# Macaron transformer block: expert feed-forward, attention, expert feed-forward in fp32

A Trainium2 kernel in raw Bass, and a series of changes to it. Each change is traced through the code, then its result is given.

The kernel keeps 2048 tokens in `X` and runs a feed-forward stage, an attention stage and a second feed-forward stage. A feed-forward stage routes each token to two of 16 experts through `xslots` and `yslots` in HBM, while two shared experts run beside it. `run_experts` takes 48 slot tiles in rounds of four, with the expert of each slot tile read from `tile_expert`. `attention` runs 8 key heads with 4 chunks each; the weights are split into high and low parts, and the output projection of one chunk runs inside the next chunk. Each engine has its own instruction stream, and inside a block counting semaphores order the streams against one another and the reuse of SBUF and PSUM buffers between engines.

## The inputs

The reference program's inputs, by name, type and shape:

~~~text
L0_attn_hidden_states: float32 [8, 256, 512]
L0_attn_Wq: float32 [4096, 512]
L0_attn_Wk: float32 [1024, 512]
L0_attn_Wv: float32 [1024, 512]
L0_attn_Wo: float32 [512, 4096]
L0_ffn_router_w: float32 [512, 16]
L0_ffn_router_b: float32 [16]
L0_ffn_router_bias: float32 [16]
L0_ffn_ew1: float32 [16, 512, 128]
L0_ffn_eb1: float32 [16, 128]
L0_ffn_ew2: float32 [16, 512, 128]
L0_ffn_eb2: float32 [16, 128]
L0_ffn_ew3: float32 [16, 128, 512]
L0_ffn_eb3: float32 [16, 512]
L0_ffn_sw1: float32 [512, 256]
L0_ffn_sb1: float32 [256]
L0_ffn_sw2: float32 [512, 256]
L0_ffn_sb2: float32 [256]
L0_ffn_sw3: float32 [256, 512]
L0_ffn_sb3: float32 [512]
~~~

## The kernel

This version passes the check below. Parts that the changes do not touch are left out, as marked.

~~~python
from contextlib import ExitStack
import concourse.bass as bass
from concourse import mybir
F32 = mybir.dt.float32
F32R = mybir.dt.float32r
ACT = mybir.ActivationFunctionType
ALU = mybir.AluOpType
AX_X = mybir.AxisListType.X
P = 128
BATCH, SEQ, DIM = 8, 256, 512
TOKENS = BATCH * SEQ
TILES = TOKENS // P
KT = DIM // P
CHUNK = 512
CHUNKS = TOKENS // CHUNK
CT = CHUNK // P
EXPERTS, INTER, GROUPS_R = 16, 128, 4
SLICES = EXPERTS + 2
W_UP, W_DOWN = KT * INTER, DIM
W_SLICE = 2 * W_UP + W_DOWN
RAW_SLICE = W_SLICE + 2
HEADS, KV, HD = 32, 8, 128
QPK = HEADS // KV
W_QKV = (QPK + 2) * DIM
W_O = QPK * DIM
EPS = 1e-5
RING = 4
SLOT_TILES = -(-(2 * TILES + EXPERTS - 1) // RING) * RING
TRI_AT = 3 * P + 2 * SEQ
BIG = 1e30
PARTS = ((0, 0), (0, 1), (1, 0))
def bc(ap, shape):
    return ap.unsqueeze(len(shape) - 1).to_broadcast(list(shape))
class Semaphores:
    def __init__(self, nc, ctx, tag):
        self.nc, self.ctx, self.tag, self.all = nc, ctx, tag, []
    def __call__(self, name):
        self.all.append(self.ctx.enter_context(self.nc.semaphore(name + self.tag)))
        return self.all[-1]
    def clear(self):
        with self.nc.Block() as block:
            @block.gpsimd
            def _(pool):
                for s in self.all:
                    pool.sem_clear(s)
def each(eng, count, body):
    body(0)
    with eng.Fori(1, count) as i:
        body(i)
def normalise(nc, ctx, sem, tag, X, XT, ident, work, moments, start, router_w=None, logits=None,
# ... lines 51 to 54 left out
    stats = ctx.enter_context(nc.sbuf_tensor(f"stats{tag}", [P, TILES, 6], F32))
    std = ctx.enter_context(nc.sbuf_tensor(f"std{tag}", [P, TILES], F32))
    eps = ctx.enter_context(nc.sbuf_tensor(f"eps{tag}", [P, 1], F32))
# ... lines 58 to 61 left out
    with ExitStack() as inner:
        bank = [inner.enter_context(nc.psum_tensor(f"turn{i}{tag}", [P, KT, P], F32)) for i in range(CT)]
        if router_w is not None:
            logit_rows = [inner.enter_context(nc.psum_tensor(f"logit_rows{i}{tag}", [P, CHUNK], F32)) for i in range(2)]
        block = inner.enter_context(nc.Block())
        def is_first(c):
            return isinstance(c, int) and c == 0
# ... lines 69 to 81 left out
            def low_parts(c):
                for b in range(CT):
                    cols = bass.ds((c * CT + b) * P, P)
                    dve.wait_ge(high_ready, c * CT + b + 1)
                    dve.tensor_tensor(XT[1][:, :, cols], bank[b][:], XT[0][:, :, cols].bitcast(F32),
                                      ALU.subtract).then_inc(low_ready, 1)
# ... lines 88 to 101 left out
            def _(pool):
                pool.memset(zeros[0][:], 0.0).then_inc(zeros[1], 1)
        @block.scalar
        def _(act):
# ... lines 106 to 108 left out
            def copy_rows(c, half):
                act.wait_ge(rows_done, c + 1)
                act.activation(rows[0:EXPERTS, bass.ds(c * CHUNK, CHUNK)], logit_rows[half][0:EXPERTS, :], ACT.Copy).then_inc(rows_copied, 1)
            def four_tiles(c):
                for b in range(CT):
                    t = c * CT + b
                    act.wait_ge(turned, t + 1)
                    act.activation(XT[0][:, :, bass.ds(t * P, P)], bank[b][:], ACT.Copy).then_inc(high_ready, 1)
            for c in range(CHUNKS):
                four_tiles(c)
# ... lines 119 to 125 left out
        def _(pe):
            def route(c, half):
                pe.wait_ge(high_ready, (c + 1) * CT)
                if c >= 2:
                    pe.wait_ge(rows_copied, c - 1)
                for k in range(KT):
                    last = pe.matmul(logit_rows[half][0:EXPERTS, :], router_w[:, k, :], XT[0][:, k, c * CHUNK:(c + 1) * CHUNK],
                                     start=(k == 0), stop=(k == KT - 1))
                last.then_inc(rows_done, 1)
            def four_tiles(c):
                for b in range(CT):
                    t = c * CT + b
                    pe.wait_ge(xn_ready, t + 1)
                    if not is_first(c):
                        pe.wait_ge(low_ready if split else high_ready, t - CT + 1)
                    for k in range(KT):
                        last = pe.transpose(bank[b][:, k, :], xn[:, b, k * P:(k + 1) * P], ident[:])
                    last.then_inc(turned, 1)
# ... lines 144 to 147 left out
            else:
# ... lines 149 to 154 left out
                route(CHUNKS - 1, 1)
                pe.wait_ge(rows_copied, CHUNKS)
                for t in range(TILES):
                    pe.transpose(logits[:, t * EXPERTS:(t + 1) * EXPERTS], rows[0:EXPERTS, t * P:(t + 1) * P],
                                 ident[0:EXPERTS, 0:EXPERTS])
def shared_expert(nc, ctx, inner, sem, tag, first_chunk, X, XT, picks, ident, weights):
    w, b, b3, w_in = weights
    def bank(name):
        return inner.enter_context(nc.psum_tensor(name + tag, [P, CHUNK], F32))
    up1, up2, y = [bank(f"up1_{j}_{first_chunk}") for j in range(2)], bank(f"up2_{first_chunk}"), [bank(f"y{t}_{first_chunk}") for t in range(CT)]
    gates, silu, prod = (ctx.enter_context(nc.sbuf_tensor(f"{x}_{first_chunk}{tag}", [P, 2, CHUNK], F32)) for x in ("gates", "silu", "prod"))
    gates_ones, gates_turned, gates_copied, up1_done, up2_done, silu_done, lin_done, prod_done, y_done, y_added = (
        sem(f"{x}_{first_chunk}") for x in
        "gates_ones gates_turned gates_copied up1_done up2_done silu_done lin_done prod_done y_done y_added".split())
    def up(pe, i, j):
        s, at_token = 2 * i + j, (first_chunk + i) * CHUNK
        pe.wait_ge(w_in, 48)
        if i:
            pe.wait_ge(silu_done, s - 1)
        for out, at, done in ((up1[j], 0, up1_done), (up2, W_UP, up2_done)):
            if out is up2 and s:
                pe.wait_ge(lin_done, s)
            for k in range(KT):
                last = pe.matmul(out[:], w[:, j, at + k * P:at + (k + 1) * P], XT[:, k, at_token:at_token + CHUNK],
                                 start=(k == 0), stop=(k == KT - 1))
            last.then_inc(done, 1)
    def turn_gates(pe, i, out):
        if i:
            pe.wait_ge(gates_copied, i)
        for t in range(CT):
            last = pe.transpose(out[0:EXPERTS, t * P:(t + 1) * P], picks[:, (first_chunk + i) * CT + t, :], ident[:])
        last.then_inc(gates_turned, 1)
    def copy_gates(dve, i, turned):
        if i == 0:
            dve.memset(gates[0:EXPERTS + 1, :, :], 1.0).then_inc(gates_ones, 1)
            dve.wait_ge(gates_ones, 1)
        dve.wait_ge(gates_turned, i + 1)
        dve.tensor_copy(gates[0:EXPERTS, i, :], turned[0:EXPERTS, :]).then_inc(gates_copied, 1)
# ... lines 193 to 203 left out
    def products(pool, i):
        for j in range(2):
            s = 2 * i + j
            pool.wait_ge(silu_done, s + 1)
            pool.wait_ge(lin_done, s + 1)
            pool.tensor_tensor(prod[:, j, :], silu[:, j, :], prod[:, j, :], ALU.mult).then_inc(prod_done, 1)
    def down(pe, i):
        if i:
            pe.wait_ge(y_added, i * CT)
        pe.wait_ge(gates_copied, i + 1)
        for t in range(CT):
            pe.matmul(y[t][:], gates[0:EXPERTS + 1, i, t * P:(t + 1) * P], b3[0:EXPERTS + 1, :], start=True, stop=False)
            for j in range(2):
                pe.wait_ge(prod_done, 2 * i + j + 1)
                last = pe.matmul(y[t][:], prod[:, j, t * P:(t + 1) * P], w[:, j, 2 * W_UP:W_SLICE], start=False, stop=(j == 1))
            last.then_inc(y_done, 1)
    def add(dve, i):
        for t in range(CT):
            at = (first_chunk + i) * CT + t
            dve.wait_ge(y_done, i * CT + t + 1)
            dve.scalar_tensor_tensor(X[:, at, :], y[t][:], 0.5, X[:, at, :], ALU.mult, ALU.add).then_inc(y_added, 1)
    return up, turn_gates, copy_gates, hidden, products, down, add, y_added
def route_and_share(nc, ctx, sem, pool_sem, tag, X, XT, moments, logits, rows, tri, tile_index, ident, weights, routed, picks, xslots, filled):
# ... lines 227 to 232 left out
    def sb(name, shape, dt=F32):
        return ctx.enter_context(nc.sbuf_tensor(name + tag, shape, dt))
# ... lines 235 to 252 left out
    with ExitStack() as inner:
# ... lines 254 to 257 left out
        def _(dve):
            done = [0]
            def link(ins):
                done[0] += 1
                ins.then_inc(step, 1)
                dve.wait_ge(step, done[0])
            def first_max(values, marks, candidate, idx, shape):
                link(dve.tensor_reduce(m1[:], values, AX_X, ALU.max))
                link(dve.tensor_tensor(candidate, values, bc(m1[:], shape), ALU.is_equal))
                link(dve.tensor_tensor(candidate, candidate, idx, ALU.mult))
                link(dve.tensor_reduce(low[:], candidate, AX_X, ALU.min))
                link(dve.tensor_tensor(marks, candidate, bc(low[:], shape), ALU.is_equal))
# ... lines 270 to 314 left out
            link(dve.tensor_reduce(owner[:], before, AX_X, ALU.add))
            dve.tensor_scalar(tile_expert[:], owner[:], EXPERTS - 1.0, None, ALU.min).then_inc(routed_ready, 1)
            copy_gates(dve, 0, logits)
            copy_gates(dve, 1, logits)
            def rows_again(c):
                for t in range(c * CT, (c + 1) * CT):
                    if t >= RING:
                        dve.wait_ge(sent[t % RING], 32 * (t // RING))
                    dve.tensor_scalar(xn[:, t % RING, :], X[:, t, :], mean_var[:, t, 0:1], rstd[:, t:t + 1],
                                      ALU.subtract, ALU.mult).then_inc(xn_ready, 1)
                dve.wait_ge(xn_ready, (c + 1) * CT)
# ... lines 326 to 332 left out
        def _(pool):
            def send(c):
                for t in range(c * CT, (c + 1) * CT):
                    pool.wait_ge(routed_ready, 2)
                    pool.wait_ge(xn_ready, t + 1)
                    for k in range(2):
                        pool.indirect_dma_start(xslots, bass.IndirectOffsetOnAxis(ap=pos[:, k, t:t + 1], axis=0),
                                                xn[:, t % RING, :], None).then_inc(sent[t % RING], 16)
            products(pool, 0)
            pool.wait_ge(filled, 32)
# ... lines 343 to 350 left out
        def _(act):
            act.wait_ge(shifted, 1)
            act.activation(ex[:], lg[:], ACT.Exp).then_inc(exped, 1)
            shared_hidden(act, 0)
            shared_hidden(act, 1)
# ... lines 356 to 375 left out
def run_experts(nc, ctx, sem, pool_sem, tag, ident, W, w_in, b12, b12_in, b12_dram, tile_expert, xslots, yslots):
    def sb(name, shape, dt=F32):
        return ctx.enter_context(nc.sbuf_tensor(name + tag, shape, dt))
# ... lines 379 to 384 left out
    with ExitStack() as inner:
        def bank(name, width):
            return [inner.enter_context(nc.psum_tensor(f"{name}{i}{tag}", [P, CHUNK], F32))[:, 0:width] for i in range(2)]
        xt_bank = [b.rearrange("p (k n) -> p k n", k=KT) for b in bank("xtb", DIM)]
        up_bank, ht_bank, y_bank = bank("upb", 2 * INTER), bank("htb", P), bank("yb", DIM)
        block = inner.enter_context(nc.Block())
        def rounds(eng, step):
            def body(i):
                for r in range(RING):
                    step(i * RING + r, r)
            each(eng, SLOT_TILES // RING, body)
        @block.sync
        def _(sp):
            def step(j, r):
                if not (isinstance(j, int) and j < RING):
                    sp.wait_ge(turned, j - RING + 1)
                sp.dma_start(xg[:, r, :], xslots[bass.ds(j * P, P), :]).then_inc(x_in[r], 16)
                if isinstance(j, int) and j == RING - 1:
                    sp.dma_start(b12[:], b12_dram.partition_broadcast(P)).then_inc(b12_in, 16)
            rounds(sp, step)
        @block.gpsimd
        def _(pool):
            def step(j, r):
                pool.wait_ge(y_copied, j + 1)
                pool.dma_start(yslots[bass.ds(j * P, P), :], yo[:, r, :]).then_inc(y_out[r], 16)
            rounds(pool, step)
            for r in range(RING):
                pool.wait_ge(y_out[r], 16 * (SLOT_TILES // RING))
        @block.tensor
        def _(pe):
            def turn(j, r):
                pe.wait_ge(x_in[r], 16 * (j // RING + 1) if isinstance(j, int) else 16 * (j // RING) + 16)
                if not (isinstance(j, int) and j < 2):
                    pe.wait_ge(xt_copied, j - 1)
                for k in range(KT):
                    last = pe.transpose(xt_bank[r % 2][:, k, :], xg[:, r, k * P:(k + 1) * P], ident[:])
                last.then_inc(turned, 1)
            def owner_of(j):
                return pe.value_load(tile_expert[0:1, bass.ds(j, 1)], min_val=0, max_val=EXPERTS - 1)
            def up(j, b, e, ks):
                pe.wait_ge(xt_copied, j + 1)
                if not (isinstance(j, int) and j < 2):
                    pe.wait_ge(biased, j - 1)
                for k in ks:
                    last = pe.matmul(up_bank[b], xgt[:, b, k, :], W[:, e, 2 * k * INTER:2 * (k + 1) * INTER],
                                     start=(k == 0), stop=(k == KT - 1))
                if ks[-1] == KT - 1:
                    last.then_inc(upped, 1)
            def turn_hidden(j, b):
                pe.wait_ge(multiplied, j + 1)
                if not (isinstance(j, int) and j < 2):
                    pe.wait_ge(h_copied, j - 1)
                pe.transpose(ht_bank[b], h[:, b, :], ident[:]).then_inc(h_turned, 1)
            def down(j, b, e):
                pe.wait_ge(h_copied, j + 1)
                if not (isinstance(j, int) and j < 2):
                    pe.wait_ge(y_copied, j - 1)
                pe.matmul(y_bank[b], ht[:, b, :], W[:, e, 2 * W_UP:W_SLICE], start=True, stop=True).then_inc(downed, 1)
            first, second = range(KT // 2), range(KT // 2, KT)
            def body(i):
                back = 0 if isinstance(i, int) else -2
                _, loaded = nc.values_load_multi_w_load_instructions(
                    tile_expert[0:1, bass.ds(i * RING + back, RING - 1 - back)], engines=(mybir.EngineType.PE,), min_val=0, max_val=EXPERTS - 1)
                owner = dict(zip(range(back, RING - 1), loaded))
                for r in range(RING):
                    j = i * RING + r
                    turn(j, r)
                    if r - 1 >= back:
                        up(j - 1, (r + 1) % 2, owner[r - 1], first)
                    if r - 2 >= back:
                        turn_hidden(j - 2, r % 2)
                    if r - 1 >= back:
                        up(j - 1, (r + 1) % 2, owner[r - 1], second)
                    if r - 2 >= back:
                        down(j - 2, r % 2, owner[r - 2])
            pe.wait_ge(w_in, 16 * EXPERTS)
            each(pe, SLOT_TILES // RING, body)
            e1, e2 = owner_of(SLOT_TILES - 1), owner_of(SLOT_TILES - 2)
            up(SLOT_TILES - 1, 1, e1, first)
            turn_hidden(SLOT_TILES - 2, 0)
            up(SLOT_TILES - 1, 1, e1, second)
            down(SLOT_TILES - 2, 0, e2)
            turn_hidden(SLOT_TILES - 1, 1)
            down(SLOT_TILES - 1, 1, e1)
        @block.scalar
        def _(act):
            def silu_of(j, b):
                act.wait_ge(biased, j + 1)
                if not (isinstance(j, int) and j < 2):
                    act.wait_ge(multiplied, j - 1)
                act.activation(silu[:, b, :], act_in[:, b, 0:INTER], ACT.Silu).then_inc(silued, 1)
            def copy_out(j, r):
                act.wait_ge(downed, j + 1)
                if not (isinstance(j, int) and j < RING):
                    act.wait_ge(y_out[r], 16 * (j // RING))
                act.activation(yo[:, r, :], y_bank[r % 2], ACT.Copy).then_inc(y_copied, 1)
            def step(j, r):
                act.wait_ge(turned, j + 1)
                if not (isinstance(j, int) and j < 2):
                    act.wait_ge(upped, j - 1)
                act.activation(xgt[:, r % 2, :, :], xt_bank[r % 2], ACT.Copy).then_inc(xt_copied, 1)
                if not (isinstance(j, int) and j < 1):
                    silu_of(j - 1, (r + 1) % 2)
                if not (isinstance(j, int) and j < 2):
                    copy_out(j - 2, (r - 2) % RING)
# ... lines 490 to 494 left out
        def _(dve):
# ... lines 496 to 506 left out
            def copy_turned(j, b):
                dve.wait_ge(h_turned, j + 1)
                if not (isinstance(j, int) and j < 2):
                    dve.wait_ge(downed, j - 1)
                dve.tensor_copy(ht[:, b, :], ht_bank[b]).then_inc(h_copied, 1)
            def step(j, r):
                if not (isinstance(j, int) and j < 2):
                    copy_turned(j - 2, r % 2)
                if not (isinstance(j, int) and j < 1):
                    hidden(j - 1, (r + 1) % 2)
# ... lines 517 to 521 left out
def combine(nc, ctx, sem, pool_sem, tag, X, XT, picks, ident, weights, load_shared, pos, half_gate, yslots, out_dram):
    got = ctx.enter_context(nc.sbuf_tensor("got" + tag, [P, RING, 2, DIM], F32))
    landed = [pool_sem(f"landed{i}_") for i in range(RING)]
    first_added, added, stored = sem("first_added"), sem("both_added"), sem("stored")
    with ExitStack() as inner:
        turned = inner.enter_context(nc.psum_tensor("turned" + tag, [P, CHUNK], F32))
# ... lines 528 to 531 left out
        def _(pool):
            def fetch(c):
                for t in range(c * CT, (c + 1) * CT):
                    if t >= RING:
                        pool.wait_ge(added, t - RING + 1)
                    for k in range(2):
                        pool.indirect_dma_start(got[:, t % RING, k, :], None, yslots,
                                                bass.IndirectOffsetOnAxis(ap=pos[:, k, t:t + 1], axis=0)).then_inc(landed[t % RING], 16)
            fetch(0)
            fetch(1)
# ... lines 542 to 546 left out
        def _(act):
            shared_hidden(act, 0)
            shared_hidden(act, 1)
        @block.tensor
        def _(pe):
            turn_gates(pe, 0, turned)
            turn_gates(pe, 1, turned)
            up(pe, 0, 0)
            up(pe, 0, 1)
            down(pe, 0)
            up(pe, 1, 0)
            up(pe, 1, 1)
            down(pe, 1)
        @block.vector
        def _(dve):
            def add(t, k, done):
                dve.scalar_tensor_tensor(X[:, t, :], got[:, t % RING, k, :], half_gate[:, k, t:t + 1], X[:, t, :],
                                         ALU.mult, ALU.add).then_inc(done, 1)
            def add_experts(c):
                for t in range(c * CT, (c + 1) * CT):
                    dve.wait_ge(landed[t % RING], 32 * (t // RING + 1))
                    add(t, 0, first_added)
                    dve.wait_ge(first_added, t + 1)
                    add(t, 1, added)
            copy_gates(dve, 0, turned)
            copy_gates(dve, 1, turned)
            for c in range(3):
                add_experts(c)
            dve.wait_ge(added, 3 * CT)
            add_shared(dve, 0)
            add_experts(3)
            dve.wait_ge(added, 4 * CT)
            add_shared(dve, 1)
        @block.sync
        def _(sp):
            load_shared(sp)
            if out_dram is not None:
                for t in range(TILES):
                    sp.wait_ge(added, t + 1)
                    if t >= 2 * CT:
                        sp.wait_ge(y_added, t - 2 * CT + 1)
                    sp.dma_start(out_dram[:, t, :], X[:, t, :]).then_inc(stored, 16)
                sp.wait_ge(stored, 16 * TILES)
def attention(nc, ctx, sem, X, XT, ident, a_dram, loads, loaded):
    def sb(name, shape, dt=F32):
        return ctx.enter_context(nc.sbuf_tensor(name, shape, dt))
# ... lines 593 to 601 left out
    raw_qkv_in, raw_o_in, consts_in = loaded
    names = ("qkv_high qkv_low o_high o_low proj_done swap_done rope_mul rope_sin rope_add "
             "vt_copied v_turned_back v_copied scored masked max_done sub_done exp_done sum_done inv_done p_ready "
             "p_turned pt_copied pv_done oh_done ol_done wo_done added").split()
    s = {name: sem("a_" + name) for name in names}
    (qkv_high, qkv_low, o_high, o_low, proj_done, swap_done, rope_mul, rope_sin, rope_add,
     vt_copied, v_back, v_copied, scored, masked, max_done, sub_done, exp_done, sum_done, inv_done, p_ready,
     p_turned, pt_copied, pv_done, oh_done, ol_done, wo_done, added) = [s[x] for x in names]
    ROPES, PROJ = QPK + 1, QPK + 2
    NCH = KV * CHUNKS
    scale = float(HD) ** -0.5
    H = HD // 2
    with ExitStack() as inner:
        def bank(name, shape):
            return inner.enter_context(nc.psum_tensor(name, shape, F32))
# ... lines 617 to 621 left out
        def mix_bank(u):
            return (pv if u % 2 == 0 else proj[1])[:]
        def turn_bank(u):
            return (score[0] if u == 3 else turn)[:]
        block = inner.enter_context(nc.Block())
        @block.sync
        def _(sp):
            with sp.Fori(1, KV) as g:
                sp.wait_ge(qkv_low, PROJ * g)
                sp.dma_start(raw_qkv[:], a_dram[g, :, 0:W_QKV]).then_inc(raw_qkv_in, 16)
                sp.wait_ge(o_low, QPK * g)
                sp.dma_start(raw_o[:], a_dram[g, :, W_QKV:W_QKV + W_O]).then_inc(raw_o_in, 16)
        @block.tensor
        def _(pe):
            def project(n, g, c, i):
                pe.wait_ge(qkv_low, PROJ * g + i + 1)
                if i == 1:
                    pe.wait_ge(vt_copied, n)
                    pe.wait_ge(ol_done, CT * n)
                else:
                    pe.wait_ge(rope_mul, ROPES * n + max(i - 1, 0))
                for k in range(KT):
                    for m, (a, b) in enumerate(PARTS):
                        last = pe.matmul(proj[i % 2][:], Wqkv[a][:, i * DIM + k * P:i * DIM + (k + 1) * P],
                                         XT[b][:, k, bass.ds(c * CHUNK, CHUNK)],
                                         start=(k == 0 and m == 0), stop=(k == KT - 1 and m == 2))
                last.then_inc(proj_done, 1)
            def out_proj(n, g, t, heads=range(QPK)):
                if heads[0] == 0:
                    pe.wait_ge(o_low, QPK * g + QPK)
                    pe.wait_ge(ol_done, CT * n + t + 1)
                    pe.wait_ge(added, CT * n + max(t - 1, 0))
                for h in heads:
                    for m, (a, b) in enumerate(PARTS):
                        last = pe.matmul(yo[t % 2][:], heads_out[a][:, h, t * P:(t + 1) * P], Wo[b][:, h * DIM:(h + 1) * DIM],
                                         start=(h == 0 and m == 0), stop=(h == QPK - 1 and m == 2))
                if heads[-1] == QPK - 1:
                    last.then_inc(wo_done, 1)
            def turn_v(n):
                pe.wait_ge(vt_copied, n + 1)
                pe.wait_ge(pt_copied, CT * n)
                for t in range(CT):
                    last = pe.transpose(turn[:, t, :], v_turned[:, t * P:(t + 1) * P], ident[:])
                last.then_inc(v_back, 1)
            def scores(n, u):
                pe.wait_ge(rope_add, ROPES * (n + 1))
                pe.wait_ge(masked, CT * n + max(u - 1, 0))
                key_tile = u ^ 1
                for h in range(QPK):
                    last = pe.matmul(score[u % 2][:, h, :], qk[:, 1 + h, u * P:(u + 1) * P],
                                     qk[:, 0, key_tile * P:(key_tile + 1) * P], start=True, stop=True)
                last.then_inc(scored, 1)
            def turn_probs(n, u):
                pe.wait_ge(p_ready, CT * n + u + 1)
                if u == 0:
                    pe.wait_ge(v_copied, n + 1)
                elif u == 3:
                    pe.wait_ge(masked, CT * n + 3)
                else:
                    pe.wait_ge(pt_copied, CT * n + u)
                for h in range(QPK):
                    last = pe.transpose(turn_bank(u)[:, h, :], probs[:, u % 2, h, :], ident[:])
                last.then_inc(p_turned, 1)
            def mix(n, u):
                pe.wait_ge(pt_copied, CT * n + u + 1)
                pe.wait_ge(ol_done, CT * n + max(u - 1, 0))
                pe.matmul(mix_bank(u), v[:, u ^ 1, :], probs_t[:, u % 2, :],
                          start=True, stop=True).then_inc(pv_done, 1)
            def chunk(n, g, c, before):
                for i in range(PROJ):
                    project(n, g, c, i)
                if before:
                    out_proj(*before, 0)
                turn_v(n)
                scores(n, 0)
                scores(n, 1)
                if before:
                    out_proj(*before, 1)
                scores(n, 2)
                scores(n, 3)
                if before:
                    out_proj(*before, 2, [0])
                turn_probs(n, 0)
                if before:
                    out_proj(*before, 2, [1, 2])
                turn_probs(n, 1)
                if before:
                    out_proj(*before, 2, [3])
                mix(n, 0)
                mix(n, 1)
                if before:
                    out_proj(*before, 3)
                turn_probs(n, 2)
                turn_probs(n, 3)
                mix(n, 2)
                mix(n, 3)
            chunk(0, 0, 0, None)
            with pe.Fori(1, NCH) as n:
                chunk(n, n // CHUNKS, n % CHUNKS, (n - 1, (n - 1) // CHUNKS))
            for t in range(CT):
                out_proj(NCH - 1, KV - 1, t)
        def by_head(eng, body, split_qkv, split_o):
            for i in range(PROJ):
                split_qkv(0, i)
            def head(g, last):
                body(g * CHUNKS, lambda i: None)
                body(g * CHUNKS + 1, lambda i: split_o(g, i) if i < QPK else None)
                body(g * CHUNKS + 2, lambda i: None)
                body(g * CHUNKS + 3, lambda i: None if last else split_qkv(g + 1, i))
            each(eng, KV - 1, lambda g: head(g, False))
            head(KV - 1, True)
        @block.scalar
        def _(act):
            def split_qkv(g, i):
                act.wait_ge(raw_qkv_in, 16 * (g + 1))
                if not (isinstance(g, int) and g == 0):
                    act.wait_ge(proj_done, PROJ * CHUNKS * g - PROJ + i + 1)
                act.activation(Wqkv[0][:, i * DIM:(i + 1) * DIM], raw_qkv[:, i * DIM:(i + 1) * DIM], ACT.Copy).then_inc(qkv_high, 1)
            def split_o(g, h):
                act.wait_ge(raw_o_in, 16 * (g + 1))
                act.wait_ge(wo_done, CHUNKS * CT * g)
                act.activation(Wo[0][:, h * DIM:(h + 1) * DIM], raw_o[:, h * DIM:(h + 1) * DIM], ACT.Copy).then_inc(o_high, 1)
            def body(n, between):
                for r in range(ROPES):
                    act.wait_ge(proj_done, PROJ * n + r + 1)
                    act.wait_ge(rope_add, ROPES * n + max(r - 1, 0))
                    act.activation(swapped[0:H, r % 2, :], proj[r % 2][H:HD, :], ACT.Copy)
                    act.activation(swapped[H:HD, r % 2, :], proj[r % 2][0:H, :], ACT.Copy).then_inc(swap_done, 1)
                    between(r)
                act.wait_ge(proj_done, PROJ * (n + 1))
                act.wait_ge(v_back, n)
                act.activation(v_turned[:], proj[1][:], ACT.Copy).then_inc(vt_copied, 1)
                between(ROPES)
                act.wait_ge(v_back, n + 1)
                act.wait_ge(pv_done, CT * n)
                act.activation(v[:], turn[:], ACT.Copy).then_inc(v_copied, 1)
                def exp(u):
                    act.wait_ge(sub_done, CT * n + u + 1)
                    act.activation(probs[:, u % 2, :, :], probs[:, u % 2, :, :], ACT.Exp, scale=scale).then_inc(exp_done, 1)
                def copy_turned(u):
                    act.wait_ge(p_turned, CT * n + u + 1)
                    act.wait_ge(pv_done, CT * n + max(u - 1, 0))
                    act.activation(probs_t[:, u % 2, :], turn_bank(u).rearrange("p h q -> p (h q)"), ACT.Copy).then_inc(pt_copied, 1)
                def high(u):
                    act.wait_ge(pv_done, CT * n + u + 1)
                    act.activation(heads_out[0][:, :, u * P:(u + 1) * P], mix_bank(u).rearrange("p (h q) -> p h q", h=QPK), ACT.Copy).then_inc(oh_done, 1)
                exp(0)
                exp(1)
                copy_turned(0)
                copy_turned(1)
                exp(2)
                high(0)
                exp(3)
                high(1)
                copy_turned(2)
                copy_turned(3)
                high(2)
                high(3)
            by_head(act, body, split_qkv, split_o)
        @block.gpsimd
        def _(pool):
            def split_qkv(g, i):
                pool.wait_ge(qkv_high, PROJ * g + i + 1)
                cols = slice(i * DIM, (i + 1) * DIM)
                pool.tensor_tensor(Wqkv[1][:, cols], raw_qkv[:, cols], Wqkv[0][:, cols].bitcast(F32), ALU.subtract).then_inc(qkv_low, 1)
            def split_o(g, h):
                pool.wait_ge(o_high, QPK * g + h + 1)
                cols = slice(h * DIM, (h + 1) * DIM)
                pool.tensor_tensor(Wo[1][:, cols], raw_o[:, cols], Wo[0][:, cols].bitcast(F32), ALU.subtract).then_inc(o_low, 1)
            def body(n, between):
                for r in range(ROPES):
                    pool.wait_ge(swap_done, ROPES * n + r + 1)
                    part = swapped[:, r % 2, :].rearrange("p (b s) -> p b s", s=SEQ)
                    pool.tensor_tensor(part, part, rotary[:, 1, :].unsqueeze(1).to_broadcast([P, CHUNK // SEQ, SEQ]),
                                       ALU.mult).then_inc(rope_sin, 1)
                    between(r)
                between(ROPES)
                def subtract(u):
                    pool.wait_ge(max_done, CT * n + u + 1)
                    pool.tensor_tensor(probs[:, u % 2, :, :], probs[:, u % 2, :, :], bc(row_max[:, u % 2, :], (P, QPK, P)),
                                       ALU.subtract).then_inc(sub_done, 1)
                def divide(u):
                    pool.wait_ge(inv_done, CT * n + u + 1)
                    pool.tensor_tensor(probs[:, u % 2, :, :], probs[:, u % 2, :, :], bc(row_inv[:, u % 2, :], (P, QPK, P)),
                                       ALU.mult).then_inc(p_ready, 1)
                subtract(0)
                subtract(1)
                divide(0)
                divide(1)
                subtract(2)
                subtract(3)
                divide(2)
                divide(3)
            pool.wait_ge(consts_in, 32)
            by_head(pool, body, split_qkv, split_o)
        @block.vector
        def _(dve):
            def multiply(n, r):
                dve.wait_ge(swap_done, ROPES * n + r + 1)
                dve.wait_ge(rope_add, ROPES * n + max(r - 1, 0))
                dve.tensor_tensor(straight[:, r % 2, :].rearrange("p (b s) -> p b s", s=SEQ),
                                  proj[r % 2][:].rearrange("p (b s) -> p b s", s=SEQ),
                                  rotary[:, 0, :].unsqueeze(1).to_broadcast([P, CHUNK // SEQ, SEQ]), ALU.mult).then_inc(rope_mul, 1)
            def add_halves(n, r):
                dve.wait_ge(rope_sin, ROPES * n + r + 1)
                dve.wait_ge(rope_mul, ROPES * n + r + 1)
                dve.wait_ge(scored, CT * n)
                dve.tensor_tensor(qk[:, r, :], straight[:, r % 2, :], swapped[:, r % 2, :], ALU.add).then_inc(rope_add, 1)
            def mask_and_max(n, u):
                dve.wait_ge(scored, CT * n + u + 1)
                dve.wait_ge(p_turned, CT * n + max(u - 1, 0))
                dve.tensor_tensor(probs[:, u % 2, :, :], score[u % 2][:],
                                  masks[:, u % 2, :].unsqueeze(1).to_broadcast([P, QPK, P]), ALU.add).then_inc(masked, 1)
                dve.wait_ge(masked, CT * n + u + 1)
                dve.wait_ge(sub_done, CT * n + max(u - 1, 0))
                dve.tensor_reduce(row_max[:, u % 2, :], probs[:, u % 2, :, :], AX_X, ALU.max).then_inc(max_done, 1)
            def inverse_sum(n, u):
                dve.wait_ge(exp_done, CT * n + u + 1)
                dve.tensor_reduce(row_sum[:, u % 2, :], probs[:, u % 2, :, :], AX_X, ALU.add).then_inc(sum_done, 1)
                dve.wait_ge(sum_done, CT * n + u + 1)
                dve.wait_ge(p_ready, CT * n + max(u - 1, 0))
                dve.reciprocal(row_inv[:, u % 2, :], row_sum[:, u % 2, :]).then_inc(inv_done, 1)
            def low(n, u):
                dve.wait_ge(oh_done, CT * n + u + 1)
                dve.tensor_tensor(heads_out[1][:, :, u * P:(u + 1) * P], mix_bank(u).rearrange("p (h q) -> p h q", h=QPK),
                                  heads_out[0][:, :, u * P:(u + 1) * P].bitcast(F32), ALU.subtract).then_inc(ol_done, 1)
            def add_out(n, c, t):
                dve.wait_ge(wo_done, CT * n + t + 1)
                dve.tensor_tensor(X[:, c * CT + t, :], yo[t % 2][:], X[:, c * CT + t, :], ALU.add).then_inc(added, 1)
            def chunk(n, before):
                for r in range(ROPES):
# ... lines 853 to 856 left out
                if before:
                    add_out(*before, 0)
                mask_and_max(n, 0)
                mask_and_max(n, 1)
                inverse_sum(n, 0)
                inverse_sum(n, 1)
                if before:
                    add_out(*before, 1)
                mask_and_max(n, 2)
                mask_and_max(n, 3)
                inverse_sum(n, 2)
                low(n, 0)
                inverse_sum(n, 3)
                if before:
                    add_out(*before, 2)
                low(n, 1)
                if before:
                    add_out(*before, 3)
                low(n, 2)
                low(n, 3)
            dve.wait_ge(consts_in, 32)
            chunk(0, None)
            with dve.Fori(1, NCH) as n:
                chunk(n, (n - 1, (n - 1) % CHUNKS))
            for t in range(CT):
                add_out(NCH - 1, CHUNKS - 1, t)
def macaron_block(nc, x, w_ffn, b12_dram, b3_dram, router_dram, rows_dram, w_attn, consts_dram, out):
    x_v = x.rearrange("(t p) d -> p t d", p=P)
    out_v = out.rearrange("(t p) d -> p t d", p=P)
    xslots = nc.dram_tensor("xslots", [SLOT_TILES * P, DIM], F32, kind="Internal").ap()
    yslots = nc.dram_tensor("yslots", [SLOT_TILES * P, DIM], F32, kind="Internal").ap()
    with ExitStack() as ctx:
        def sb(name, shape, dt=F32):
            return ctx.enter_context(nc.sbuf_tensor(name, shape, dt))
        X = sb("X", [P, TILES, DIM])
        ident = sb("ident", [P, P])
        filled = ctx.enter_context(nc.semaphore("filled"))
        x_in = [ctx.enter_context(nc.semaphore(f"x_in{c}")) for c in range(CHUNKS)]
        ident_in = ctx.enter_context(nc.semaphore("ident_in"))
        def ffn(tag, first, last):
            with ExitStack() as own:
                sem = Semaphores(nc, own, tag)
                pool_sem = Semaphores(nc, ctx, tag)
                def sb(name, shape, dt=F32, ctx=own):
                    return ctx.enter_context(nc.sbuf_tensor(name + tag, shape, dt))
                XT = sb("xt", [P, KT, TOKENS])
                W = sb("w_experts", [P, EXPERTS, W_SLICE])
# ... lines 904 to 909 left out
                def shared_weights(ctx, which):
                    w, b, b3 = sb(f"shared_w{which}", [P, 2, W_SLICE], ctx=ctx), sb(f"shared_b{which}", [P, 2, 2], ctx=ctx), sb(f"b3_{which}", [P, DIM], ctx=ctx)
                    arrived = shared_in[which]
                    def load(sp):
                        sp.dma_start(w[:], w_ffn[EXPERTS:SLICES, :, 0:W_SLICE].rearrange("j p b -> p j b")).then_inc(arrived, 16)
                        sp.dma_start(b[:], w_ffn[EXPERTS:SLICES, :, W_SLICE:RAW_SLICE].rearrange("j p b -> p j b")).then_inc(arrived, 16)
                        sp.dma_start(b3[0:EXPERTS + 1, :], b3_dram).then_inc(arrived, 16)
                    return (w, b, b3, arrived), load
                with ExitStack() as early:
# ... lines 919 to 924 left out
                    logits = early.enter_context(nc.psum_tensor("logits" + tag, [P, CHUNK], F32))
                    def start(sp):
# ... lines 927 to 932 left out
                        sp.dma_start(tri[:], consts_dram[:, TRI_AT:TRI_AT + P]).then_inc(params_in, 16)
                        sp.dma_start(tile_index[:], consts_dram[:, TRI_AT + P:TRI_AT + P + SLOT_TILES]).then_inc(params_in, 16)
                        load_shared(sp)
                        if first:
                            sp.wait_ge(zeroed, 1)
                            for half in range(2):
                                sp.dma_start(xslots.rearrange("(j p) d -> p j d", p=P)[:, :, half * (DIM // 2):(half + 1) * (DIM // 2)],
                                             zeros[:].unsqueeze(1).to_broadcast([P, SLOT_TILES, DIM // 2])).then_inc(filled, 16)
                        for e in range(EXPERTS):
                            sp.dma_start(W[:, e, :], w_ffn[e, :, 0:W_SLICE]).then_inc(w_in, 16)
# ... lines 943 to 960 left out
        with ExitStack() as own:
            sem = Semaphores(nc, own, "_a")
            def sb(name, shape, dt=F32, ctx=own):
                return ctx.enter_context(nc.sbuf_tensor(name, shape, dt))
            XT = [sb("xt_high", [P, KT, TOKENS], F32R), sb("xt_low", [P, KT, TOKENS], F32R)]
# ... lines 966 to 968 left out
            def start(sp):
                halves = "p (a b) -> p a b"
                sp.dma_start(raw_qkv[:], w_attn[0, :, 0:W_QKV]).then_inc(raw_qkv_in, 16)
                sp.dma_start(raw_o[:], w_attn[0, :, W_QKV:W_QKV + W_O]).then_inc(raw_o_in, 16)
                sp.dma_start(rotary[:], consts_dram[:, P:P + 2 * SEQ].rearrange(halves, a=2)).then_inc(consts_in, 16)
                sp.dma_start(masks[:], consts_dram[:, P + 2 * SEQ:2 * SEQ + 3 * P].rearrange(halves, a=2)).then_inc(consts_in, 16)
# ... lines 975 to 981 left out
def kernel(**inputs):
# ... lines 983 to 986 left out
    a = {k.replace("L0_", ""): _np.asarray(v) for k, v in inputs.items()}
    def up(w):
        return w.reshape(len(w), KT, P, -1).transpose(0, 2, 1, 3).reshape(len(w), P, -1)
    def halves(w):
        return w.reshape(DIM, 2, INTER).transpose(1, 0, 2)
    def heads(w, n):
        return w.reshape(KV, n // KV, HD, KT, P).transpose(0, 4, 1, 3, 2).reshape(KV, P, -1)
    experts_up = up(_np.concatenate([a["ffn_ew1"], a["ffn_ew2"]], axis=2))
# ... lines 995 to 1013 left out
    tile_index = _np.tile(_np.arange(SLOT_TILES, dtype=_np.float32), (P, 1))
# ... lines 1015 to 1019 left out
    for name in arrays:
        arrays[name] = _np.ascontiguousarray(arrays[name])
        args.append(nc.dram_tensor(name, arrays[name].shape, _mybir.dt.from_np(arrays[name].dtype), kind="ExternalInput").ap())
    args.append(nc.dram_tensor("out", (TOKENS, DIM), _mybir.dt.float32, kind="ExternalOutput").ap())
# ... lines 1024 to 1027 left out
~~~

## The check

Each version is built for the chip and then run in the instruction-level simulator with its race detector on. The run must end, and the outputs must be finite and agree with the reference within bounds. A version can fail by a data race (a PSUM bank conflict among them), a semaphore race, a deadlock, NaN or inf, wrong values, a read of memory that it has not written, or a refusal by the build. The simulator fills memory that was never written with NaN and refuses most reads of bytes that still belong to an earlier tile.

## Change 1, to the kernel above

This one passes the check and is taken as given; a later change starts from it.

~~~diff
--- before.py
+++ after.py
@@ -441,24 +441,23 @@
                     pe.wait_ge(y_copied, j - 1)
                 pe.matmul(y_bank[b], ht[:, b, :], W[:, e, 2 * W_UP:W_SLICE], start=True, stop=True).then_inc(downed, 1)
             first, second = range(KT // 2), range(KT // 2, KT)
-            def body(i):
-                back = 0 if isinstance(i, int) else -2
-                _, loaded = nc.values_load_multi_w_load_instructions(
-                    tile_expert[0:1, bass.ds(i * RING + back, RING - 1 - back)], engines=(mybir.EngineType.PE,), min_val=0, max_val=EXPERTS - 1)
-                owner = dict(zip(range(back, RING - 1), loaded))
-                for r in range(RING):
-                    j = i * RING + r
-                    turn(j, r)
-                    if r - 1 >= back:
-                        up(j - 1, (r + 1) % 2, owner[r - 1], first)
-                    if r - 2 >= back:
-                        turn_hidden(j - 2, r % 2)
-                    if r - 1 >= back:
-                        up(j - 1, (r + 1) % 2, owner[r - 1], second)
-                    if r - 2 >= back:
-                        down(j - 2, r % 2, owner[r - 2])
+            def step(j, r):
+                has_up, has_down = not (isinstance(j, int) and j < 1), not (isinstance(j, int) and j < 2)
+                if has_up:
+                    e_up = owner_of(j - 1)
+                if has_down:
+                    e_down = owner_of(j - 2)
+                turn(j, r)
+                if has_up:
+                    up(j - 1, (r + 1) % 2, e_up, first)
+                if has_down:
+                    turn_hidden(j - 2, r % 2)
+                if has_up:
+                    up(j - 1, (r + 1) % 2, e_up, second)
+                if has_down:
+                    down(j - 2, r % 2, e_down)
             pe.wait_ge(w_in, 16 * EXPERTS)
-            each(pe, SLOT_TILES // RING, body)
+            rounds(pe, step)
             e1, e2 = owner_of(SLOT_TILES - 1), owner_of(SLOT_TILES - 2)
             up(SLOT_TILES - 1, 1, e1, first)
             turn_hidden(SLOT_TILES - 2, 0)
~~~

## Change 2, on top of change 1

~~~diff
--- before.py
+++ after.py
@@ -645,17 +645,15 @@
                                          XT[b][:, k, bass.ds(c * CHUNK, CHUNK)],
                                          start=(k == 0 and m == 0), stop=(k == KT - 1 and m == 2))
                 last.then_inc(proj_done, 1)
-            def out_proj(n, g, t, heads=range(QPK)):
-                if heads[0] == 0:
-                    pe.wait_ge(o_low, QPK * g + QPK)
-                    pe.wait_ge(ol_done, CT * n + t + 1)
-                    pe.wait_ge(added, CT * n + max(t - 1, 0))
-                for h in heads:
+            def out_proj(n, g, t):
+                pe.wait_ge(o_low, QPK * g + QPK)
+                pe.wait_ge(ol_done, CT * n + t + 1)
+                pe.wait_ge(added, CT * n + max(t - 1, 0))
+                for h in range(QPK):
                     for m, (a, b) in enumerate(PARTS):
                         last = pe.matmul(yo[t % 2][:], heads_out[a][:, h, t * P:(t + 1) * P], Wo[b][:, h * DIM:(h + 1) * DIM],
                                          start=(h == 0 and m == 0), stop=(h == QPK - 1 and m == 2))
-                if heads[-1] == QPK - 1:
-                    last.then_inc(wo_done, 1)
+                last.then_inc(wo_done, 1)
             def turn_v(n):
                 pe.wait_ge(vt_copied, n + 1)
                 pe.wait_ge(pt_copied, CT * n)
@@ -696,16 +694,11 @@
                 scores(n, 1)
                 if before:
                     out_proj(*before, 1)
+                    out_proj(*before, 2)
+                turn_probs(n, 0)
                 scores(n, 2)
+                turn_probs(n, 1)
                 scores(n, 3)
-                if before:
-                    out_proj(*before, 2, [0])
-                turn_probs(n, 0)
-                if before:
-                    out_proj(*before, 2, [1, 2])
-                turn_probs(n, 1)
-                if before:
-                    out_proj(*before, 2, [3])
                 mix(n, 0)
                 mix(n, 1)
                 if before:
@@ -723,10 +716,16 @@
             for i in range(PROJ):
                 split_qkv(0, i)
             def head(g, last):
-                body(g * CHUNKS, lambda i: None)
-                body(g * CHUNKS + 1, lambda i: split_o(g, i) if i < QPK else None)
-                body(g * CHUNKS + 2, lambda i: None)
-                body(g * CHUNKS + 3, lambda i: None if last else split_qkv(g + 1, i))
+                body(g * CHUNKS, lambda u: None)
+                for h in range(QPK):
+                    split_o(g, h)
+                with eng.Fori(1, CHUNKS - 1) as c:
+                    body(g * CHUNKS + c, lambda u: None)
+                def after(u):
+                    if not last and u < 3:
+                        split_qkv(g + 1, 2 * u)
+                        split_qkv(g + 1, 2 * u + 1)
+                body(g * CHUNKS + CHUNKS - 1, after)
             each(eng, KV - 1, lambda g: head(g, False))
             head(KV - 1, True)
         @block.scalar
@@ -740,17 +739,15 @@
                 act.wait_ge(raw_o_in, 16 * (g + 1))
                 act.wait_ge(wo_done, CHUNKS * CT * g)
                 act.activation(Wo[0][:, h * DIM:(h + 1) * DIM], raw_o[:, h * DIM:(h + 1) * DIM], ACT.Copy).then_inc(o_high, 1)
-            def body(n, between):
+            def body(n, after):
                 for r in range(ROPES):
                     act.wait_ge(proj_done, PROJ * n + r + 1)
                     act.wait_ge(rope_add, ROPES * n + max(r - 1, 0))
                     act.activation(swapped[0:H, r % 2, :], proj[r % 2][H:HD, :], ACT.Copy)
                     act.activation(swapped[H:HD, r % 2, :], proj[r % 2][0:H, :], ACT.Copy).then_inc(swap_done, 1)
-                    between(r)
                 act.wait_ge(proj_done, PROJ * (n + 1))
                 act.wait_ge(v_back, n)
                 act.activation(v_turned[:], proj[1][:], ACT.Copy).then_inc(vt_copied, 1)
-                between(ROPES)
                 act.wait_ge(v_back, n + 1)
                 act.wait_ge(pv_done, CT * n)
                 act.activation(v[:], turn[:], ACT.Copy).then_inc(v_copied, 1)
@@ -768,13 +765,16 @@
                 exp(1)
                 copy_turned(0)
                 copy_turned(1)
+                high(0)
+                after(0)
                 exp(2)
-                high(0)
+                high(1)
                 exp(3)
-                high(1)
                 copy_turned(2)
                 copy_turned(3)
+                after(1)
                 high(2)
+                after(2)
                 high(3)
             by_head(act, body, split_qkv, split_o)
         @block.gpsimd
@@ -787,14 +787,12 @@
                 pool.wait_ge(o_high, QPK * g + h + 1)
                 cols = slice(h * DIM, (h + 1) * DIM)
                 pool.tensor_tensor(Wo[1][:, cols], raw_o[:, cols], Wo[0][:, cols].bitcast(F32), ALU.subtract).then_inc(o_low, 1)
-            def body(n, between):
+            def body(n, after):
                 for r in range(ROPES):
                     pool.wait_ge(swap_done, ROPES * n + r + 1)
                     part = swapped[:, r % 2, :].rearrange("p (b s) -> p b s", s=SEQ)
                     pool.tensor_tensor(part, part, rotary[:, 1, :].unsqueeze(1).to_broadcast([P, CHUNK // SEQ, SEQ]),
                                        ALU.mult).then_inc(rope_sin, 1)
-                    between(r)
-                between(ROPES)
                 def subtract(u):
                     pool.wait_ge(max_done, CT * n + u + 1)
                     pool.tensor_tensor(probs[:, u % 2, :, :], probs[:, u % 2, :, :], bc(row_max[:, u % 2, :], (P, QPK, P)),
@@ -807,10 +805,13 @@
                 subtract(1)
                 divide(0)
                 divide(1)
+                after(0)
                 subtract(2)
                 subtract(3)
                 divide(2)
                 divide(3)
+                after(1)
+                after(2)
             pool.wait_ge(consts_in, 32)
             by_head(pool, body, split_qkv, split_o)
         @block.vector
@@ -861,14 +862,13 @@
                 inverse_sum(n, 1)
                 if before:
                     add_out(*before, 1)
+                    add_out(*before, 2)
                 mask_and_max(n, 2)
                 mask_and_max(n, 3)
+                low(n, 0)
                 inverse_sum(n, 2)
-                low(n, 0)
+                low(n, 1)
                 inverse_sum(n, 3)
-                if before:
-                    add_out(*before, 2)
-                low(n, 1)
                 if before:
                     add_out(*before, 3)
                 low(n, 2)
~~~

The change makes `out_proj` unsplit, reorders the attention chunk on four engines, and moves `split_o` and `split_qkv` between or late inside chunk bodies. Two things are to be checked: whether every wait in the reordered streams is met by work not queued behind it, and whether `split_qkv` and `split_o` overwrite `Wqkv` and `Wo` only after the previous head's last `project` and `out_proj` reads.

In a head's last chunk, n = 4g + 3, Pool's `after(0)` waits for `qkv_high` ahead of `subtract(2)`. The scalar engine raises it behind `high(0)`, which waits for `mix(n, 0)`. Up to and including `mix(n, 1)`, the call right behind that mix, the tensor queue needs `masked` 4n + 2, `p_ready` 4n + 2 and `pt_copied` 4n + 2. These come from `mask_and_max(n, 1)`, `divide(1)` and `copy_turned(1)`, each ahead of the moved calls in its queue. `add_out(*before, 2)` needs `out_proj(*before, 2)`, now ahead of `turn_probs(n, 0)` and waiting for `added` from `add_out(*before, 0)`. `low(n, 1)` needs `high(1)`, which stands before `exp(3)`; `exp(2)` before it needs only `subtract(2)`, fed by `mask_and_max(n, 2)`. No wait points behind itself.

`split_qkv(g + 1, i)` waits for `proj_done` 24(g + 1) - 6 + i + 1 = 6(4g + 3) + i + 1, the last `project` that reads slice i. `split_o(g, h)` waits for `wo_done` 16g, every `out_proj` through chunk 4g - 1; those run in chunk 4g ahead of `mix(n, 2)`, and `body` of that chunk precedes `split_o`. Pool writes the low parts only after `qkv_high` and `o_high`.

Verdict: it passes the check.

Result: the version passed the check.

## Change 3, to the kernel above

~~~diff
--- before.py
+++ after.py
@@ -747,7 +747,6 @@
                     act.wait_ge(rope_add, ROPES * n + max(r - 1, 0))
                     act.activation(swapped[0:H, r % 2, :], proj[r % 2][H:HD, :], ACT.Copy)
                     act.activation(swapped[H:HD, r % 2, :], proj[r % 2][0:H, :], ACT.Copy).then_inc(swap_done, 1)
-                    between(r)
                 act.wait_ge(proj_done, PROJ * (n + 1))
                 act.wait_ge(v_back, n)
                 act.activation(v_turned[:], proj[1][:], ACT.Copy).then_inc(vt_copied, 1)
~~~

The change removes the `between(r)` call from the rope loop of the scalar engine's `body`, leaving `between(ROPES)` there and both calls in the Pool engine's `body`. Two things are to be checked: whether `o_high` and `qkv_high` still reach every count that the Pool engine's `split_o` and `split_qkv` wait for, and whether `Wo[0]` and `Wqkv[0]` are fully written for each head before the matmuls read them.

`split_o` on the scalar engine, the increment of `o_high`, is reached only through the callback `lambda i: split_o(g, i) if i < QPK else None`. The scalar `body` now calls only `between(ROPES)`, with i = 5, and 5 < 4 is false. `o_high` stays at 0. Pool still calls `between(r)`: in chunk 1, after its r = 0 product has raised `rope_sin` to 6, `split_o(0, 0)` waits for `o_high` >= 1 and never passes.

Pool's r = 1 product is queued behind that wait, so `rope_sin` never reaches 7. `add_halves(1, 1)` on the vector engine needs 7, so `rope_add` stays at 6. The scalar engine at r = 3 waits for `rope_add` >= 5 + 2 = 7, so `swap_done` never reaches 9. `multiply(1, 3)` needs that 9, so `rope_mul` cannot reach 9, which `project` with i = 5 needs. All four engines stand.

`Wo[0]` is never written. `Wqkv[0]` has a second fault: in chunk 3 only slice 5 could be split, so `qkv_high` could reach 7 at most, where Pool's `split_qkv(1, 1)` waits for 8. Chunk 1 stops the kernel before that.

Verdict: it deadlocks.

Result: the version deadlocked.

~~~text
DeadlockException: Deadlock detected!
simulate(): machine quiescent with 43 timeline(s) still parked — deadlock:
  core 0 I-3015: parked on DeviceAcquire { device: Engine { engine: PE, component: WAIT_STAGE }, role: OTHER, parts: DeviceParts { mask: 65535, mode: 0 } }
  core 0 I-3015: parked on SemWait { wait: SyncWait { sync_type: semaphore, id: 202, ant_name: Some("a_rope_mul_a"), wait_mode: sem_ge_reg, wait_value: None, wait_reg: Some("PE_tmp_3012") }, receive_overhead_ns: 29 }
  core 0 I-3016: parked on DeviceAcquire { device: Engine { engine: PE, component: WAIT_STAGE }, role: OTHER, parts: DeviceParts { mask: 65535, mode: 0 } }
  core 0 I-3017: parked on DeviceAcquire { device: Engine { engine: PE, component: WAIT_STAGE }, role: OTHER, parts: DeviceParts { mask: 65535, mode: 0 } }
[cut]
~~~

## Change 4, to the kernel above

~~~diff
--- before.py
+++ after.py
@@ -697,16 +697,11 @@
                 scores(n, 1)
                 if before:
                     out_proj(*before, 1)
+                    out_proj(*before, 2)
+                turn_probs(n, 0)
                 scores(n, 2)
+                turn_probs(n, 1)
                 scores(n, 3)
-                if before:
-                    out_proj(*before, 2, [0])
-                turn_probs(n, 0)
-                if before:
-                    out_proj(*before, 2, [1, 2])
-                turn_probs(n, 1)
-                if before:
-                    out_proj(*before, 2, [3])
                 mix(n, 0)
                 mix(n, 1)
                 if before:
~~~

The change issues `out_proj(*before, 2)` whole after `out_proj(*before, 1)` and puts `turn_probs(n, 0)` ahead of `scores(n, 2)` and `turn_probs(n, 1)` between it and `scores(n, 3)`. Two things are to be checked: whether the waits on `p_ready`, `pt_copied`, `scored` and `masked` form no cycle with the unchanged engines' orders, and whether `yo[0]` is rewritten only after `add_out(*before, 0)` has read it.

`turn_probs(n, 0)` waits for `p_ready` 4n + 1 and `scores(n, 2)` now stands behind it. That count comes through `scores(n, 0)`, `mask_and_max(n, 0)`, `subtract(0)`, `exp(0)`, `inverse_sum(n, 0)` and `divide(0)`. Pool runs `divide(0)` and `divide(1)` before `subtract(2)`. The vector engine runs `inverse_sum(n, 0)` and `inverse_sum(n, 1)` before `mask_and_max(n, 2)`. `turn_probs(n, 1)` also needs `pt_copied` 4n + 1 from `copy_turned(0)`, which precedes `exp(2)`. The moved scores wait for `masked` 4n + 1 and 4n + 2, from the first two masks. In return `mask_and_max(n, 2)` needs `scored` 4n + 3 and `p_turned` 4n + 1, and `mask_and_max(n, 3)` needs 4n + 4 and 4n + 2; these four tensor calls need no result of either mask. No cycle forms.

`out_proj(*before, 0)` fills `yo[0]` with 12 matmuls and raises `wo_done` to 4(n - 1) + 1. `add_out(*before, 0)` waits for it, reads `yo[0]` and raises `added` to 4(n - 1) + 1. `out_proj(*before, 2)` waits for exactly that `added` before its first matmul. The addition stands ahead of `mask_and_max(n, 0)`, so this wait depends on nothing behind it.

Verdict: it passes the check.

Result: the version passed the check.

## Change 5, on top of change 2

~~~diff
--- before.py
+++ after.py
@@ -606,6 +606,7 @@
     (qkv_high, qkv_low, o_high, o_low, proj_done, swap_done, rope_mul, rope_sin, rope_add,
      vt_copied, v_back, v_copied, scored, masked, max_done, sub_done, exp_done, sum_done, inv_done, p_ready,
      p_turned, pt_copied, pv_done, oh_done, ol_done, wo_done, added) = [s[x] for x in names]
+    stats_ready = sem("a_stats_ready")
     ROPES, PROJ = QPK + 1, QPK + 2
     NCH = KV * CHUNKS
     scale = float(HD) ** -0.5
@@ -645,15 +646,17 @@
                                          XT[b][:, k, bass.ds(c * CHUNK, CHUNK)],
                                          start=(k == 0 and m == 0), stop=(k == KT - 1 and m == 2))
                 last.then_inc(proj_done, 1)
-            def out_proj(n, g, t):
-                pe.wait_ge(o_low, QPK * g + QPK)
-                pe.wait_ge(ol_done, CT * n + t + 1)
-                pe.wait_ge(added, CT * n + max(t - 1, 0))
-                for h in range(QPK):
+            def out_proj(n, g, t, heads=range(QPK)):
+                if heads[0] == 0:
+                    pe.wait_ge(o_low, QPK * g + QPK)
+                    pe.wait_ge(ol_done, CT * n + t + 1)
+                    pe.wait_ge(added, CT * n + max(t - 1, 0))
+                for h in heads:
                     for m, (a, b) in enumerate(PARTS):
                         last = pe.matmul(yo[t % 2][:], heads_out[a][:, h, t * P:(t + 1) * P], Wo[b][:, h * DIM:(h + 1) * DIM],
                                          start=(h == 0 and m == 0), stop=(h == QPK - 1 and m == 2))
-                last.then_inc(wo_done, 1)
+                if heads[-1] == QPK - 1:
+                    last.then_inc(wo_done, 1)
             def turn_v(n):
                 pe.wait_ge(vt_copied, n + 1)
                 pe.wait_ge(pt_copied, CT * n)
@@ -694,11 +697,16 @@
                 scores(n, 1)
                 if before:
                     out_proj(*before, 1)
-                    out_proj(*before, 2)
+                scores(n, 2)
+                scores(n, 3)
+                if before:
+                    out_proj(*before, 2, [0])
                 turn_probs(n, 0)
-                scores(n, 2)
+                if before:
+                    out_proj(*before, 2, [1, 2])
                 turn_probs(n, 1)
-                scores(n, 3)
+                if before:
+                    out_proj(*before, 2, [3])
                 mix(n, 0)
                 mix(n, 1)
                 if before:
~~~

The change adds a semaphore `stats_ready`, moves `scores(n, 2)` and `scores(n, 3)` ahead of `turn_probs`, and splits `out_proj(*before, 2)` by heads around the transposes. Two things are to be checked: whether `add_out(*before, 2)`, ahead of `mask_and_max(n, 2)`, gets its `wo_done` count without work queued behind it, and whether the partial sum in `yo[0]` survives the interleaved `turn_probs`.

`add_out(*before, 2)` waits for `wo_done` 4(n - 1) + 3, raised by the call with `[3]`, behind `turn_probs(n, 1)`. Ahead of it, the scores need `masked` 4n + 1 and 4n + 2, the call with `[0]` needs `added` 4(n - 1) + 1, and the two transposes need `p_ready` 4n + 2 and `pt_copied` 4n + 1. On the vector queue `add_out(*before, 0)`, both first masks and both first `inverse_sum` calls precede `add_out(*before, 2)`. Pool runs `divide(1)` before `after(0)`, and the scalar engine runs `copy_turned(0)` before `high(0)`. The count arrives without `mask_and_max(n, 2)`. `stats_ready` gets no wait and no increment in the diff.

`start` is true only for h = 0, m = 0, and `wo_done` rises only when `heads[-1]` is 3, so `add_out` cannot read `yo[0]` halfway. `yo[0]` holds 512 fp32 columns, 2 KiB, one PSUM bank; `turn` holds 4 x 128 fp32, another whole bank. The Trainium skill's page "PSUM — Partial Sum Buffer" says a first matmul clears written bits only in its own bank. The transposes into `turn` leave the bits of `yo[0]` set, so the later heads add to the sum.

Verdict: it passes the check.

Result: the version passed the check.
